# Deformable 3×3 convolution, then ternary-weight residual convolutions with normalisations

A Trainium2 kernel in raw Bass, and a series of changes to it. Each change is traced through the code, then its result is given.

Each engine runs its own instruction queue, and explicit semaphores order the queues. The four images are normalised, and each result is split into a high part `xhi` and a remainder `xlo`, both held in two image slots (`RING`). The Tensor queue computes the offset convolution from both parts; the Activation queue moves it to `omc`, Tensor transposes turn it, and the Vector queue sums the taps into `omr`. Pool and Activation build bilinear sampling weights from `omr`, and Tensor matmuls sample and combine the patches; a branch covers offsets that reach too far. The result is normalised, added to `xs`, and passed through two convolutions with ternary weights.

## The inputs

The reference program's inputs, by name, type and shape:

~~~text
x: float32 [4, 128, 32, 32]
L0_conv_w_off: float32 [27, 128, 3, 3]
L0_conv_b_off: float32 [27]
L0_conv_weight: float32 [128, 128, 3, 3]
L0_conv_bias: float32 [128]
L0_conv_gamma: float32 [128]
L0_conv_beta: float32 [128]
L1_conv_w1: float32 [128, 128, 3, 3]
L1_conv_gamma1: float32 [128]
L1_conv_beta1: float32 [128]
L1_conv_w2: float32 [128, 128, 3, 3]
L1_conv_gamma2: float32 [128]
L1_conv_beta2: float32 [128]
~~~

## The kernel

This version passes the check below. Parts that the changes do not touch are left out, as marked.

~~~python
from contextlib import ExitStack
import concourse.bass as bass
from concourse import mybir
F32 = mybir.dt.float32
F32R = mybir.dt.float32r
I32 = mybir.dt.int32
ALU = mybir.AluOpType
ACT = mybir.ActivationFunctionType
AX = mybir.AxisListType
B, C, H, W = 4, 128, 32, 32
P = 128
K = 3
TAPS = K * K
HW = H * W
OFFC = 3 * TAPS
GRP = 32
EPS = 1e-5
BIG = 512
FOLDS = 4
REACH = 2
WR, WC = 6, 19
KW = WR * WC
HALF = W // 2
COL0 = (0, W - WC)
PAIRS = (H + K - 1) // 2
CH = (PAIRS + 1) // 2
CHUNKS = B * CH
HAT = TAPS * (WR + WC)
HATS = 4
PATCHES = 4
STACK = 3 * GRP
VSLOTS = 18
WROWS = 8
WGRPS = H // WROWS
SPECULATED = 3
RING = 2
ROWS = H + 2
PW = W + 2
TR = P // W
NT = HW // P
TILES = B * NT
def build(nc, x, w_off, b_off, wd, bias, gamma, beta, w1, g1, be1, w2, g2, be2, out):
# ... lines 43 to 45 left out
    xt = nc.dram_tensor("xt", ((B * (H + K) + K) * W, 2 * P), F32).ap()
    xt_rows = xt.rearrange("(r w) c -> r w c", w=W)
    with ExitStack() as ctx:
        def sb(name, shape, dt=F32, of=None):
            return (of or ctx).enter_context(nc.sbuf_tensor(name, shape, dt))
        def sem(name):
            return ctx.enter_context(nc.semaphore(name))
# ... lines 53 to 100 left out
        with ExitStack() as own:
            sb("gap", [P, 2, 2, TAPS * P], F32, own)
            woff_raw = sb("woff_raw", [OFFC, C * TAPS], F32, own)
            woffT = sb("woffT", [P, 2, K, STACK], F32R, own)
            wd_raw = sb("wd_raw", [P, C * TAPS], F32, own)
            omc = sb("omc", [STACK, 2, ROWS * W], F32, own)
        with ExitStack() as own:
            omu = sb("omu", [P, B * H, GRP], F32, own)
            px, py, mask = (sb(n, [P, TILES, TAPS * TR], F32, own) for n in ("px", "py", "mask"))
            zany = sb("zany", [P, HW], F32, own)
# ... lines 111 to 121 left out
        PS = ctx.enter_context(nc.psum_tensor("PS", [P, 2 * B, BIG], F32))
        OFF_PS = [PS[0:STACK, 4 + m, :] for m in range(4)]
        OM_PS = [PS[:, 4 + m, 0:4 * STACK].rearrange("p (j y c) -> p j y c", j=4, y=K) for m in range(4)]
        T_PS = [PS[:, 2 * m:2 * m + 2, :].rearrange("p a (k c) -> p (a k) c", c=P) for m in range(2)]
        S_PS = PS[0:KW, 0:3, :].rearrange("p a n -> p (a n)")
        V_PS = [PS[:, 3 + 2 * u:5 + 2 * u, 0:2 * TAPS * HALF] for u in range(2)]
        O_PS = PS[:, 7, 0:WROWS * W]
        Q_PS = PS[:, 2, P:P + K * P]
        FZ_PS = [PS[:, m, 0:P] for m in range(2)]
        FO_PS = [PS[:, 2 + m, 0:P] for m in range(2)]
        x_half = [sem(f"x_half{h}") for h in range(2)]
        x_in = [sem(f"x_in{b}") for b in range(B)]
        woff_in, wd_in, w1_in, w2_in, vec_in, boff_in = (
            sem(n) for n in ("woff_in", "wd_in", "w1_in", "w2_in", "vec_in", "boff_in"))
        gps, consts, dch, pads, zeroed, tabs, tab_ok = (
            sem(n) for n in ("gps", "consts", "dch", "pads", "zeroed", "tabs", "tab_ok"))
        gn_in, gn_mean, gn_dev, gn_msq, gn_var, gn_std, gn_ok = (
            sem(n) for n in ("gn_in", "gn_mean", "gn_dev", "gn_msq", "gn_var", "gn_std", "gn_ok"))
        xhi_top, xhi_ok, xlo_ok, xlo_second, xn_ok = (sem(n) for n in ("xhi_top", "xhi_ok", "xlo_ok", "xlo_second", "xn_ok"))
        xt_mm, xthi_ok, xtlo_ok, zpad_out = sem("xt_mm"), sem("xthi_ok"), sem("xtlo_ok"), sem("zpad_out")
        xt_out = [sem(f"xt_out{b}") for b in range(B)]
        patch_in = [sem(f"patch_in{i}") for i in range(PATCHES)]
        woff_t, woff_hi, woff_ok = sem("woff_t"), sem("woff_hi"), sem("woff_ok")
        wd_t, wd_hi, wd_ok = sem("wd_t"), sem("wd_hi"), sem("wd_ok")
        off_mm, off_tail, off_sum, off_t = (sem(n) for n in ("off_mm", "off_tail", "off_sum", "off_t"))
        rep_in = [sem(f"rep_in{b}") for b in range(B)]
        mask_ok, far_in, far_t, far_ok = (sem(n) for n in ("mask_ok", "far_in", "far_t", "far_ok"))
        hat_d, hat_a, hat_ok, rowm_ok, vt_ok = (sem(n) for n in ("hat_d", "hat_a", "hat_ok", "rowm_ok", "vt_ok"))
        s_mm, shi_ok, slo_ok = sem("s_mm"), sem("shi_ok"), sem("slo_ok")
        v_mm, vhi_ok, vlo_ok = sem("v_mm"), sem("vhi_ok"), sem("vlo_ok")
        o_mm, y_ok, y_done = sem("o_mm"), sem("y_ok"), sem("y_done")
        tern_fold, tern_ex, tern_in, tern_tr, tern_rd, tern_bc, tern_th, tern_c, tern_b, tern_ok = (
            sem(n) for n in ("tern_fold", "tern_ex", "tern_in", "tern_tr", "tern_rd", "tern_bc", "tern_th",
                             "tern_c", "tern_b", "tern_ok"))
        q_t, q_ok = sem("q_t"), sem("q_ok")
        f_om, f_pos, f_xn, f_xl, f_xw, f_zmm, f_z, f_v, f_s, f_mm, f_y, f_any = (
            sem(n) for n in ("f_om", "f_pos", "f_xn", "f_xl", "f_xw", "f_zmm", "f_z", "f_v", "f_s", "f_mm", "f_y", "f_any"))
        y_norm, x1_ok = sem("y_norm"), sem("x1_ok")
        c1_mm, c2_mm = sem("c1_mm"), sem("c2_mm")
        r1_first, r1_ok, r1hi_ok, r1lo_ok = (sem(n) for n in ("r1_first", "r1_ok", "r1hi_ok", "r1lo_ok"))
        f_scaled, f_relu, out_done = (sem(n) for n in ("f_scaled", "f_relu", "out_done"))
        out_ok = [sem(f"out_ok{n}") for n in range(2 * B)]
        POOL_CHUNKS = 3
        ACT_STORES = (4, 6)
        v_bias, v_gamma, v_beta, v_g1, v_be1, v_g2, v_be2 = (vec[:, i:i + 1] for i in range(7))
        def order(n, b):
            return {GN0: min(b, 2), GN8: 3 + 2 * b, GN1: 4 + 2 * b, BN1: 3 + 2 * B, BN2: 4 + 2 * B}[n]
        IN_LOOP = [(n, b) for b in range(B - 1) for n in (GN8, GN1) if (n, b) != (GN1, B - 2)]
        def images(n, b):
            return slice(b, B if n == GN0 and b == 2 else b + 1)
# ... lines 172 to 178 left out
        def scale_of(n, b):
            return nsm[:, n, 8, b:b + 1]
        def shift_of(n, b):
            return nsm[:, n, 9, b:b + 1]
        def inner(img, b):
            r = b % RING * ROWS + 1
            return img[:, r:r + H, 1:1 + W]
        def plain(b):
            return xb[:, b, :]
        def chunk(m, n):
            return m[:, n // 2, (n % 2) * BIG:(n % 2 + 1) * BIG]
        def ychunk(n):
            return plain(n // 2)[:, (n % 2) * BIG:(n % 2 + 1) * BIG]
        def chunk_rows(img, n):
            r = n // 2 % RING * ROWS + 1 + (n % 2) * (H // 2)
            return img[:, r:r + H // 2, 1:1 + W]
        def square(a):
            return a.rearrange("p (h w) -> p h w", w=W)
        def pixels(b):
            r = (K + b * (H + K)) * W
            return xt[r:r + HW, :].rearrange("(k p) c -> p k c", p=P)
        def pairs(n):
            return 1 if n % CH == CH - 1 else 2
        def pair_no(n, u):
            return n // CH * PAIRS + 2 * (n % CH) + u
        def pairs_through(n):
            return pair_no(n, pairs(n) - 1) + 1
        def patches_through(n):
            return sum(16 * 2 * pairs(m) for m in range(n % PATCHES, n + 1, PATCHES))
        def taps_at(n, u):
            s = 4 * (n % CH) + 2 * u
            return (K, TAPS) if s == 0 else (0, 2 * K) if s == H else (0, TAPS)
        def weights_at(m, n, part):
            v = m.rearrange("k (t p) -> k t p", p=P)
            t0, t1 = PARTS[part]
            return v[:, t0:t1, :] if pairs(n) == 2 else v[:, t0:min(t1, 2 * K), 0:P // 2]
        def om_at(n, ch):
            at = (n % CH) * GRP + ch + 2 * K
            m = omr[:, n // CH, :, :, :].rearrange("p y j c -> p (y j c)")[:, at:at + K * (CH * GRP - K)]
            return m.rearrange("p (y c) -> p y c", y=K)[:, :, 0:K]
        def hat_rows(n):
            return hat[:, n % HATS, 0:TAPS * WR]
        def hat_cols(n):
            return hat[:, n % HATS, TAPS * WR:HAT]
# ... lines 223 to 237 left out
        TAP_ORDER = [[K + 1] + [k for k in range(TAPS) if k != K + 1], [k for k in range(TAPS) if k != K + 1] + [K + 1]]
        def tap_rows(h, k):
            return (1 if (h, k // K) == (0, 0) else 0), H // 2 - (1 if (h, k // K) == (1, K - 1) else 0)
        def tap_out(m, h, k):
            r0, r1 = tap_rows(h, k)
            return square(m)[:, r0:r1, :]
        def tap_in(img, b, h, k):
            r0, r1 = tap_rows(h, k)
            r = b % RING * ROWS + h * (H // 2) + k // K
            return img[:, r + r0:r + r1, k % K:k % K + W]
        PARTS = ((0, 4), (4, TAPS))
        PIECES = ((8, 7), (6, 5, 4), (3, 2), (1, 0))
        def piece_at(n, place):
            m = 2 * n + place - 5
            b, r = m // (2 * CH), m % (2 * CH)
            return (b, r // 4, r % 4) if 0 <= b < B and r < 4 * WGRPS else None
        def ends_in(n):
            p = piece_at(n, 0)
            return p[0:2] if p and p[2] == len(PIECES) - 1 else None
        PIECES_SPECULATED = sum(piece_at(n, place) is not None for n in range(SPECULATED) for place in range(2))
        assert PIECES_SPECULATED == 1
        TERN = SPECULATED
        TURNS = [TERN + m for m in (11, 12, 13, 14, 15, 20)]
        woff_sum = PS[:, 0, 0:TAPS * OFFC].rearrange("p (y x o) -> p x y o", y=K, x=K)
        def woff_part(lo):
            return woffT[:, lo, :, :].rearrange("p x (y g) -> p x y g", y=K)[:, :, :, 0:OFFC]
        block = ctx.enter_context(nc.Block())
        @block.sync
        def _(sp):
# ... lines 267 to 272 left out
            for i, v in enumerate((bias, gamma, beta, g1, be1, g2, be2)):
                sp.dma_start(vec[:, i:i + 1], v.rearrange("(c a) -> c a", a=1)).then_inc(vec_in, 16)
            sp.wait_ge(pads, 11)
            for b in range(B + 1):
                r = b * (H + K) * W
                sp.dma_start(xt[r:r + K * W, :], zpad[:, :]).then_inc(zpad_out, 16)
            def store_pixels(b):
                sp.wait_ge(xtlo_ok, b + 1)
                sp.dma_start(pixels(b), xtt[:, b % 2, :, :, :].rearrange("p k a c -> p k (a c)").bitcast(F32)).then_inc(xt_out[b], 16)
            def replicate(b):
                sp.wait_ge(mask_ok, b + 1)
                for ky in range(1, K):
                    for src, dst, j in ((0, ky * GRP, 0), (P - ky * GRP, 0, 1)):
                        n = P - ky * GRP if j == 0 else ky * GRP
                        sp.dma_start(omr[dst:dst + n, b, K - 1 - ky, j:j + H // 4, :],
                                     omr[src:src + n, b, K - 1, 0:H // 4, :]).then_inc(rep_in[b], 16)
            def fetch_patches(n):
                b = n // CH
# ... lines 291 to 322 left out
        def _(pool):
# ... lines 324 to 326 left out
            g.memset(g16[:, :], 0.125).then_inc(gps, 1)
            pool.wait_ge(gps, 3)
            g.affine_select(out=ident[:, :], in_=ident[:, :], compare_op=ALU.is_equal, fill=0.0, base=0,
                            pattern=[[-1, P]], channel_multiplier=1).then_inc(consts, 1)
            for m, n in ((g32, 4), (g16, 8)):
                v = m[:, :].rearrange("p (g n) -> p g n", n=n)
                g.affine_select(out=v, in_=v, compare_op=ALU.is_ge, fill=0.0, base=0,
                                pattern=[[-n, P // n], [0, n]], channel_multiplier=1).then_inc(gps, 1)
            pool.wait_ge(gps, 5)
            for m, n in ((g32, 4), (g16, 8)):
                v = m[:, :].rearrange("p (g n) -> p g n", n=n)
                g.affine_select(out=v, in_=v, compare_op=ALU.is_ge, fill=0.0, base=n - 1,
                                pattern=[[n, P // n], [0, n]], channel_multiplier=-1).then_inc(consts, 1)
            for img in (xhi, xlo):
                m = img[:, :, :].bitcast(F32)
                by_image = m.rearrange("p (b r) w -> p b r w", b=RING)
                for border in (by_image[:, :, 0, :], by_image[:, :, ROWS - 1, :], by_image[:, :, 1:ROWS - 1, 0:PW:PW - 1]):
                    g.memset(border, 0.0).then_inc(pads, 1)
            g.iota(ci[:, 0:1], [[0, 1]], base=0, channel_multiplier=1).then_inc(tabs, 1)
            g.iota(coli[:, :], [[-1, K], [1, WC]], base=1, channel_multiplier=0).then_inc(tabs, 1)
            g.iota(rowi[:, :], [[1, WR]], base=-2, channel_multiplier=0).then_inc(tabs, 1)
            for border in (omr[:, :, :, 0:CH:CH - 1, :].rearrange("p b y j c -> p (b y) j c"), omc[:, :, 0:W],
                           omc[:, :, (H + 1) * W:ROWS * W], omr[:, :, K - 1, 1:CH - 1, OFFC:GRP], zpad[:, :]):
                g.memset(border, 0.0).then_inc(pads, 1)
            g.memset(ones[:, :], 1.0).then_inc(consts, 1)
            g.iota(bxi[:, :], [[0, K], [1, K]], base=-1, channel_multiplier=0).then_inc(consts, 1)
            g.iota(colw[:, :], [[1, W]], base=0, channel_multiplier=0).then_inc(consts, 1)
            g.iota(byi[:, :], [[TR, NT], [1, K], [0, K], [1, TR]], base=-1, channel_multiplier=0).then_inc(consts, 1)
            for i, arrived in enumerate((w1_in, w2_in)):
                pool.wait_ge(arrived, 16)
                n = C * TAPS
                for level in range(FOLDS):
                    src = wraw[i] if level == 0 else fold[i]
                    n //= 2
                    g.tensor_tensor(fold[i][:, 0:n], src[:, 0:n], src[:, n:2 * n], ALU.add).then_inc(tern_fold, 1)
                    pool.wait_ge(tern_fold, FOLDS * i + level + 1)
                if i == 0:
                    pool.wait_ge(xn_ok, 2)
                    g.tensor_tensor(inner(xlo, 1), square(plain(1)), inner(xhi, 1), ALU.subtract).then_inc(xlo_second, 1)
            def distances(n):
                if n == 0:
                    pool.wait_ge(tab_ok, 2)
                if n % CH == 0:
                    pool.wait_ge(rep_in[n // CH], 64)
                if n >= HATS:
                    pool.wait_ge(vt_ok, n - HATS + 1)
                g.tensor_tensor(hat_rows(n).rearrange("p (y x r) -> p y x r", y=K, x=K),
                                om_at(n, 0).unsqueeze(3).to_broadcast([P, K, K, WR]),
                                rtab[:, :].unsqueeze(1).unsqueeze(1).to_broadcast([P, K, K, WR]), ALU.subtract).then_inc(hat_d, 1)
                g.tensor_tensor(hat_cols(n).rearrange("p (y x j) -> p y x j", y=K, x=K),
                                om_at(n, TAPS).unsqueeze(3).to_broadcast([P, K, K, WC]),
                                ctab[:, :, :].unsqueeze(1).to_broadcast([P, K, K, WC]), ALU.subtract).then_inc(hat_d, 1)
            def outer(n):
                pool.wait_ge(hat_d, 2 * n + 2)
                pool.wait_ge(hat_ok, n + 1)
                if n >= 2:
                    pool.wait_ge(vt_ok, n - 1)
                g.tensor_tensor(rowm[:, n % 2, :, :].rearrange("p (y x) r -> p y x r", y=K),
                                hat_rows(n).rearrange("p (y x r) -> p y x r", y=K, x=K),
                                om_at(n, 2 * TAPS).unsqueeze(3).to_broadcast([P, K, K, WR]), ALU.mult).then_inc(rowm_ok, 1)
                pool.wait_ge(rowm_ok, n + 1)
                if n >= 2:
                    pool.wait_ge(s_mm, 2 * n - 2)
                g.tensor_tensor(vt[:, n % 2, :, :].rearrange("p t (r j) -> p t r j", r=WR),
                                rowm[:, n % 2, :, :].unsqueeze(3).to_broadcast([P, TAPS, WR, WC]),
                                hat_cols(n).rearrange("p (t j) -> p t j", t=TAPS).unsqueeze(2)
                                .to_broadcast([P, TAPS, WR, WC]), ALU.mult).then_inc(vt_ok, 1)
            def add_y(b, h):
                pool.wait_ge(y_norm, b + 1)
                g.tensor_tensor(chunk(xs, 2 * b + h), chunk(xs, 2 * b + h), ychunk(2 * b + h), ALU.add).then_inc(x1_ok, 1)
            for n in range(-5, CHUNKS):
# ... lines 398 to 403 left out
            for n in range(POOL_CHUNKS):
                pool.wait_ge(f_relu, n + 1)
                g.tensor_tensor(ychunk(n), ychunk(n), chunk(xs, n), ALU.add).then_inc(out_ok[n], 1)
        @block.tensor
        def _(pe):
# ... lines 409 to 412 left out
            for k in range(TAPS):
                last = t.transpose(PS[:, 0, k * OFFC:(k + 1) * OFFC], v[:, k, :], ident[0:OFFC, 0:OFFC])
            last.then_inc(woff_t, 1)
            def turn_deformable(m):
# ... lines 417 to 422 left out
            def group_mean(n, b):
                pe.wait_ge(gn_in, order(n, b) + 1)
                t.matmul(group_sums(n, b)[0], (g16 if n == GN8 else g32)[:, :], mv[:, n, images(n, b), 0],
                         start=True, stop=True).then_inc(gn_mean, 1)
            def group_square(n, b):
                pe.wait_ge(gn_dev, order(n, b) + 1)
                t.matmul(group_sums(n, b)[1], (g16 if n == GN8 else g32)[:, :], nsm[:, n, 1, images(n, b)],
                         start=True, stop=True).then_inc(gn_msq, 1)
# ... lines 431 to 434 left out
            def turn_image(b):
                pe.wait_ge(xn_ok, b + 1)
                if b < 2:
                    pe.wait_ge(wd_ok, K)
                else:
                    pe.wait_ge(xtlo_ok, b - 1)
                for k in range(NT):
                    last = t.transpose(T_PS[b % 2][:, k, :], plain(b)[:, k * P:(k + 1) * P], ident[:, :])
                last.then_inc(xt_mm, 1)
            def offset_part(b, h, part):
                if (b, h, part) == (0, 0, 0):
                    pe.wait_ge(xhi_top, 1)
                elif not part:
                    pe.wait_ge(xhi_ok, b + 1)
                elif b == 1:
                    pe.wait_ge(xlo_second, 1)
                else:
                    pe.wait_ge(xlo_ok, b + 1 - (b > 1))
                if (b, h) == (1, 1):
                    pe.wait_ge(gn_var, order(GN0, 2) + 1)
                if b >= 2:
                    pe.wait_ge(off_sum, 2 * b + h - 3)
                r = b % RING * ROWS + 1 + h * (H // 2)
                for kx, lo in PASSES[part]:
                    last = t.matmul(OFF_PS[(2 * b + h) % 4], woffT[:, lo, kx, :], (xhi, xlo)[part][:, r:r + H // 2, kx:kx + W],
                                    start=(part, lo, kx) == (0, 0, 0), stop=(part, kx) == (1, K - 1))
                    for sums, n, at in SUMS.get((b, h, part), ()):
                        if (kx, lo) == at:
                            sums(GN0, n)
                if part:
                    last.then_inc(off_mm, 1)
            PASSES = [[(kx, lo) for lo in range(2) for kx in range(K)], [(kx, 0) for kx in range(K)]]
            def turn_offsets(b):
                if b == 0:
                    pe.wait_ge(pads, 11)
                pe.wait_ge(off_tail, 2 * b + 2)
                for step in range(K):
                    if step:
                        pe.wait_ge(off_t, 2 * (K * b + step))
                    for j in range(4):
                        for half in range(2):
                            ky = (step + half) % K
                            at = slice(ky * GRP, ky * GRP + GRP)
                            r = 4 * (4 * half + j) + ky
                            ins = t.transpose(OM_PS[(2 * b + half) % 4][:, j, ky, :], omc[at, b % 2, r * W:r * W + P], ident[at, at])
                            if j == 3:
                                ins.then_inc(off_t, 1)
            SUMS = {(0, 0, 0): ((group_mean, 1, (2, 0)), (group_square, 1, (2, 1))),
                    (0, 0, 1): ((group_mean, 2, (2, 0)),), (0, 1, 1): ((group_square, 2, (2, 0)),)}
            def offset_conv(b, h):
                for part in range(2):
                    offset_part(b, h, part)
            pe.wait_ge(woff_ok, 1)
            pe.wait_ge(pads, 6)
            for part in range(2):
                for h in range(2):
# ... lines 491 to 501 left out
            def turn_weights_out(n, part):
                pe.wait_ge(vt_ok, n + 1)
                if n:
                    pe.wait_ge(slo_ok, 2 * n - 1 + part)
                else:
                    pe.wait_ge(xtlo_ok, B)
                m = P if pairs(n) == 2 else P // 2
                for tap in range(PARTS[part][0], min(PARTS[part][1], taps_at(n, pairs(n) - 1)[1])):
                    last = t.transpose(S_PS[:, tap * P:tap * P + m], vt[0:m, n % 2, tap, :], ident[0:m, 0:m])
                last.then_inc(s_mm, 1)
# ... lines 512 to 547 left out
            def far_turn():
                pe.wait_ge(far_in, 1)
                t.transpose(PS[0:1, 2, P:2 * P], far[:, B:B + 1], ident[:, :]).then_inc(far_t, 1)
# ... lines 551 to 596 left out
                    pe.wait_ge(slo_ok, 2 * n + 4)
                    used = beside(n)
                if n + 2 < CHUNKS:
                    turn_weights_out(n + 2, 0)
                if piece_at(n, 1):
                    combine(*piece_at(n, 1))
                if n + 2 < CHUNKS:
                    if used:
                        pe.wait_ge(*used)
                    turn_weights_out(n + 2, 1)
            def conv_part(q, b, h, part, done):
                src, ready = ((xhi, xhi_ok), (xlo, xlo_ok))[part] if done is c1_mm else ((xhi, r1hi_ok), (xlo, r1lo_ok))[part]
                pe.wait_ge(ready, B + b + 1 - part if done is c1_mm else 2 * b + h + 1 + (h == 0))
                for i, k in enumerate(TAP_ORDER[part]):
                    last = t.matmul(tap_out(PS[:, 2 * b + h, :], h, k), q[:, k, :], tap_in(src, b, h, k),
                                    start=(i == 0 and part == 0), stop=(i == TAPS - 1 and part == 1))
                if part:
                    last.then_inc(done, 1)
            def convolutions():
                between = {(0, 0): [(group_mean, GN1, B - 2)],
                           (0, 1): [(group_square, GN1, B - 2), (group_mean, GN8, B - 1)],
                           (0, 2): [(group_square, GN8, B - 1)],
                           (1, 2): [(group_mean, GN1, B - 1)], (1, 3): [(group_square, GN1, B - 1)]}
                for b in range(B):
                    for m in range(4):
                        if (b, m) not in ((0, 0), (0, 1)):
                            conv_part(q1, b, m // 2, m % 2, c1_mm)
                        if b == 0 and m == 0:
                            continue
# ... lines 626 to 640 left out
            with pe.If(near == 1):
                for n in range(SPECULATED, CHUNKS):
                    slot(n)
                conv_part(q1, 0, 0, 0, c1_mm)
                for piece in range(1, len(PIECES)):
                    combine(B - 1, WGRPS - 1, piece)
                conv_part(q1, 0, 0, 1, c1_mm)
                pe.wait_ge(y_ok, WGRPS * B)
                convolutions()
# ... lines 650 to 690 left out
        def _(act):
# ... lines 692 to 694 left out
            act.wait_ge(zeroed, 2)
            act.dma_start(boffc[GRP:GRP + OFFC, :], b_off.rearrange("(c a) -> c a", a=1)).then_inc(boff_in, 16)
            a.activation(warm[:, :], warm[:, :], ACT.Sqrt)
            act.wait_ge(zeroed, 4)
# ... lines 699 to 712 left out
            def heads(n, b):
                act.wait_ge(gn_ok, order(n, b) + 1)
                if b >= RING:
                    act.wait_ge(off_mm if n == GN0 else c1_mm, 2 * (b - RING) + 2)
                parts = ((0, H // 2 + 1, xhi_top), (H // 2 + 1, H, xhi_ok)) if (n, b) == (GN0, 0) else ((0, H, xhi_ok),)
                for r0, r1, done in parts:
                    a.activation(inner(xhi, b)[:, r0:r1, :], square(xs[:, b, :])[:, r0:r1, :], ACT.Identity,
                                 bias=shift_of(n, b), scale=scale_of(n, b)).then_inc(done, 1)
            def whole(n, b):
                a.activation(plain(b), xs[:, b, :], ACT.Identity, bias=shift_of(n, b),
                             scale=scale_of(n, b)).then_inc(xn_ok, 1)
            def normalise_y(b):
                act.wait_ge(gn_ok, order(GN8, b) + 1)
                a.activation(plain(b), plain(b), ACT.Identity, bias=shift_of(GN8, b),
                             scale=scale_of(GN8, b)).then_inc(y_norm, 1)
            def tail(n):
                act.wait_ge(off_mm, n + 1)
                b, h = n // 2, n % 2
                if n == 0:
                    act.wait_ge(boff_in, 16)
                if b >= 2 and h == 0:
                    act.wait_ge(off_t, 2 * K * (b - 1))
                a.activation(omc[:, b % 2, (1 + h * (H // 2)) * W:(1 + (h + 1) * (H // 2)) * W], OFF_PS[n % 4],
                             ACT.Identity, bias=boffc[:, 0:1]).then_inc(off_tail, 1)
            def pixels_hi(b):
                act.wait_ge(xt_mm, b + 1)
                if b >= 2:
                    act.wait_ge(xt_out[b - 2], 16)
                a.activation(xtt[:, b % 2, :, 0, :], T_PS[b % 2], ACT.Copy).then_inc(xthi_ok, 1)
            def masks(b):
                act.wait_ge(off_sum, 2 * b + 2)
                v = omr[:, b, K - 1, 0:H // 4, 2 * TAPS:OFFC]
                a.activation(v, v, ACT.Sigmoid).then_inc(mask_ok, 1)
            def hats(n):
                v = hat[:, n % HATS, :]
                act.wait_ge(hat_d, 2 * n + 2)
                a.activation(v, v, ACT.Abs).then_inc(hat_a, 1)
                act.wait_ge(hat_a, n + 1)
                a.activation(v, v, ACT.Relu, scale=-1.0, bias=1.0).then_inc(hat_ok, 1)
            def weights_hi(n, part):
                act.wait_ge(s_mm, 2 * n + part + 1)
                if n >= 2:
                    act.wait_ge(v_mm, pairs_through(n - 2))
                a.activation(weights_at(shi[:, n % 2, :], n, part), weights_at(S_PS[:, 0:TAPS * P], n, part),
                             ACT.Copy).then_inc(shi_ok, 1)
# ... lines 758 to 764 left out
            def output(b, k):
                if k == 0:
                    act.wait_ge(xt_mm, b + 1)
                act.wait_ge(o_mm, len(PIECES) * (WGRPS * b + k + 1))
                a.activation(plain(b)[:, k * WROWS * W:(k + 1) * WROWS * W], O_PS, ACT.Identity, bias=v_bias).then_inc(y_ok, 1)
            def centre_weights(i):
                act.wait_ge(tern_th, 1)
                a.activation(wraw[i][:, :], wraw[i][:, :], ACT.Identity, bias=tw[:, 36 + i:37 + i]).then_inc(tern_c, 1)
            def copy_weights(i):
                act.wait_ge(q_t, i + 1)
                a.activation((q1, q2)[i // K][:, i % K * K:i % K * K + K, :],
                             Q_PS.rearrange("p (k o) -> p k o", k=K), ACT.Copy).then_inc(q_ok, 1)
# ... lines 777 to 807 left out
            def finish():
# ... lines 809 to 818 left out
                for n, hi in [(1, 1), (0, 1), (1, 0)] + [(n, hi) for n in range(2, 2 * B) for hi in (1, 0)]:
# ... lines 820 to 823 left out
                    dst, src, done = ((chunk(r1, n), PS[:, n, :], r1_ok), (chunk_rows(xhi, n), square(PS[:, n, :]), r1hi_ok))[hi]
                    a.activation(dst, src, ACT.Relu, bias=shift_of(BN1, 0), scale=scale_of(BN1, 0)).then_inc(done, 1)
                root(BN2, 0)
                act.wait_ge(gn_ok, order(BN2, 0) + 1)
# ... lines 828 to 880 left out
            with act.Else():
# ... lines 882 to 888 left out
                for q in range(4):
                    for r in range(4):
                        a.activation(omu[q * GRP:(q + 1) * GRP, :, :].rearrange("p (m r) c -> p m r c", r=4)[:, :, r, :]
                                     .rearrange("p (b j) c -> p b j c", b=B),
                                     omr[r * GRP:(r + 1) * GRP, :, K - 1, 0:H // 4, :], ACT.Copy).then_inc(f_om, 1)
                act.sem_inc(f_z, 2)
                for b in range(B):
# ... lines 896 to 921 left out
        def _(dve):
            d = nc.vector
            steps = [0]
            def link(ins):
                steps[0] += 1
                ins.then_inc(dch, 1)
                dve.wait_ge(dch, steps[0])
# ... lines 929 to 932 left out
            def small(n, b):
                return [nsm[:, n, i, images(n, b)] for i in range(10)]
            def square_plus(out, a_, c_, scratch):
                if a_.shape[-1] == 1:
                    return d.scalar_tensor_tensor(out=out, in0=a_, scalar=a_, in1=c_, op0=ALU.mult, op1=ALU.add)
                link(d.tensor_tensor(scratch, a_, a_, ALU.mult))
                return d.tensor_tensor(out, scratch, c_, ALU.add)
            def deviation(n, b):
                s = small(n, b)
                dve.wait_ge(gn_mean, order(n, b) + 1)
                d.tensor_scalar(s[4], group_sums(n, b)[0], -1.0, None, ALU.mult)
                link(d.tensor_tensor(s[0], mv[:, n, images(n, b), 0], group_sums(n, b)[0], ALU.subtract))
                square_plus(s[1], s[0], mv[:, n, images(n, b), 1], s[3]).then_inc(gn_dev, 1)
# ... lines 946 to 955 left out
            def scale_shift(n, b, weight=None, shift=None):
                s = small(n, b)
                dve.wait_ge(gn_std, order(n, b) + 1)
                if n == GN0:
                    d.tensor_scalar(s[7], group_sums(n, b)[1], EPS, -0.5, ALU.add, ALU.mult).then_inc(gn_var, 1)
                link(d.reciprocal(s[5], s[3]))
                inverse = s[5]
                if n == GN0 and b == 2:
                    link(d.tensor_tensor(s[6], s[5], s[5], ALU.mult))
                    link(d.tensor_tensor(s[1], s[6], s[7], ALU.mult))
                elif weight is None:
                    link(d.scalar_tensor_tensor(out=s[1], in0=s[5], scalar=s[5], in1=s[7], op0=ALU.mult, op1=ALU.mult))
                else:
                    inverse = s[6]
                    d.scalar_tensor_tensor(out=s[1], in0=s[5], scalar=s[5], in1=s[7], op0=ALU.mult, op1=ALU.mult)
                    link(d.tensor_scalar(s[6], s[5], weight, None, ALU.mult))
                link(d.scalar_tensor_tensor(out=s[8], in0=s[1], scalar=1.5, in1=inverse, op0=ALU.add, op1=ALU.mult))
                if weight is None:
                    d.tensor_tensor(s[9], s[4], s[8], ALU.mult).then_inc(gn_ok, 1)
                else:
                    d.scalar_tensor_tensor(out=s[9], in0=s[4], scalar=s[8], in1=shift, op0=ALU.mult,
                                           op1=ALU.add).then_inc(gn_ok, 1)
            def half_stats(n, b, h):
                src = xs[:, b, :] if n != GN8 else plain(b)
                return d.bn_stats(st[:, n, 2 * b + h, :], src[:, h * BIG:(h + 1) * BIG])
            def image_stats(n, b, last=True, halves=(0, 1)):
                for h in halves:
                    if (n, b) == (GN0, 0):
                        dve.wait_ge(x_half[h], 16)
                    ins = half_stats(n, b, h)
                link(ins)
                ins = d.bn_aggr(mv[:, n, b, :], st[:, n, 2 * b:2 * b + 2, :])
                if last:
                    ins.then_inc(gn_in, 1)
            def stats_x1(b):
                dve.wait_ge(x1_ok, 2 * b + 2)
                image_stats(GN1, b)
            def tails(n, b):
                dve.wait_ge(xn_ok, (B if n == GN1 else 0) + b + 1)
                d.tensor_tensor(inner(xlo, b), square(plain(b)), inner(xhi, b), ALU.subtract).then_inc(xlo_ok, 1)
            def weights_extreme(m):
                i = m // 2
                if m % 2 == 0:
                    dve.wait_ge((w1_in, w2_in)[i], 16)
                d.tensor_reduce(tw[:, 3 * i + 1 + m % 2:3 * i + 2 + m % 2], wraw[i][:, :], AX.X,
                                (ALU.max, ALU.min)[m % 2]).then_inc(tern_ex, 1)
# ... lines 1002 to 1014 left out
            def weights_thresholds():
# ... lines 1016 to 1025 left out
                d.tensor_tensor(lower, low, third, ALU.add)
                d.tensor_tensor(upper, top, third, ALU.subtract).then_inc(tern_th, 1)
            def below(i):
                dve.wait_ge(tern_c, i + 1)
                dve.wait_ge(tern_th, 1)
                if i:
                    dve.wait_ge(tern_ok, i)
                d.tensor_scalar(wscr[:, :], wraw[i][:, :], tw[:, 34 + i:35 + i], None, ALU.is_lt).then_inc(tern_b, 1)
            def ternary(i):
                dve.wait_ge(tern_b, i + 1)
                d.scalar_tensor_tensor(out=wraw[i][:, :], in0=wraw[i][:, :], scalar=tw[:, 32 + i:33 + i], in1=wscr[:, :],
                                       op0=ALU.is_gt, op1=ALU.subtract).then_inc(tern_ok, 1)
            def tern_step(step):
                if step < 4:
# ... lines 1040 to 1055 left out
            def reach():
                dve.wait_ge(far_t, 1)
                link(d.tensor_reduce(far[0:1, B + 1:B + 2], PS[0:1, 2, P:2 * P], AX.X, ALU.max))
                d.tensor_scalar(fari[0:1, 0:1], far[0:1, B + 1:B + 2], float(REACH), None, ALU.is_le).then_inc(far_ok, 1)
            def weights_lo(n, part):
                dve.wait_ge(shi_ok, 2 * n + part + 1)
                d.tensor_tensor(weights_at(slo[:, n % 2, :], n, part), weights_at(S_PS[:, 0:TAPS * P], n, part),
                                weights_at(shi[:, n % 2, :], n, part), ALU.subtract).then_inc(slo_ok, 1)
            def sampled_lo(n, u):
                if u >= pairs(n):
# ... lines 1066 to 1110 left out
            def finish():
# ... lines 1112 to 1120 left out
                dve.wait_ge(y_norm, B)
                d.tensor_tensor(xs[:, B - 1, :], xs[:, B - 1, :], plain(B - 1), ALU.add).then_inc(x1_ok, 2)
                stats_x1(B - 1)
                tails(GN1, B - 2)
# ... lines 1125 to 1127 left out
                tails(GN1, B - 1)
                def conv_stats(n, done):
                    for m in range(2 * B):
                        dve.wait_ge(done, m + 1)
                        ins = d.bn_stats(st[:, n, m, :], PS[:, m, :])
                    link(ins)
                    d.bn_aggr(mv[:, n, 0, :], st[:, n, :, :]).then_inc(gn_in, 1)
                conv_stats(BN1, c1_mm)
                variance(BN1, 0)
                scale_shift(BN1, 0, v_g1, v_be1)
# ... lines 1138 to 1141 left out
                for n in range(2 * B):
                    dve.wait_ge(r1_ok, n) if n else dve.wait_ge(r1_first, 2)
                    dve.wait_ge(r1hi_ok, n + 1 + (n == 0))
                    d.tensor_tensor(chunk_rows(xlo, n), square(chunk(r1, n)), chunk_rows(xhi, n), ALU.subtract).then_inc(r1lo_ok, 1)
                conv_stats(BN2, c2_mm)
                variance(BN2, 0)
# ... lines 1148 to 1155 left out
            image_stats(GN0, 0)
            deviation(GN0, 0)
            scale_shift(GN0, 0)
            dve.wait_ge(woff_hi, 1)
            d.tensor_tensor(woff_part(1), woff_sum, woff_part(0), ALU.subtract).then_inc(woff_ok, 1)
            dve.wait_ge(x_in[1], 16)
            image_stats(GN0, 1)
            deviation(GN0, 1)
            tails(GN0, 0)
            scale_shift(GN0, 1)
            for m in range(K):
                dve.wait_ge(wd_hi, m + 1)
                d.tensor_tensor(wdlo[:, K * m:K * m + K, :], PS[:, 1 + m, 0:K * P].rearrange("p (k o) -> p k o", k=K),
                                wdhi[:, K * m:K * m + K, :], ALU.subtract).then_inc(wd_ok, 1)
            for b in (2, 3):
                dve.wait_ge(x_in[b], 16)
                image_stats(GN0, b, last=b == B - 1)
            deviation(GN0, 2)
            dve.wait_ge(tabs, 3)
            d.tensor_scalar(ci[:, 1:2], ci[:, 0:1], W - 1, None, ALU.bitwise_and)
            d.tensor_scalar(ci[:, 2:3], ci[:, 0:1], 4, 1, ALU.logical_shift_right, ALU.bitwise_and)
            link(d.tensor_scalar(ci[:, 3:4], ci[:, 0:1], 5, 1, ALU.logical_shift_right, ALU.bitwise_and))
            d.tensor_copy(ctab[:, :, :].rearrange("p k j -> p (k j)"), coli[:, :])
            d.tensor_copy(rtab[:, :], rowi[:, :])
            link(d.tensor_copy(cf[:, 1:4], ci[:, 1:4]))
            link(d.scalar_tensor_tensor(out=cf[:, 0:1], in0=cf[:, 2:3], scalar=float(COL0[1]), in1=cf[:, 1:2],
                                        op0=ALU.mult, op1=ALU.subtract))
            d.tensor_scalar(ctab[:, :, :], ctab[:, :, :], cf[:, 0:1], None, ALU.add).then_inc(tab_ok, 1)
            d.tensor_scalar(rtab[:, :], rtab[:, :], cf[:, 3:4], None, ALU.subtract).then_inc(tab_ok, 1)
            scale_shift(GN0, 2)
            def pixels_lo(b):
                dve.wait_ge(xthi_ok, b + 1)
                d.tensor_tensor(xtt[:, b % 2, :, 1, :], T_PS[b % 2], xtt[:, b % 2, :, 0, :], ALU.subtract).then_inc(xtlo_ok, 1)
            def offsets(n):
                dve.wait_ge(off_t, 2 * K * (n // 2 + 1))
                d.tensor_reduce(omr[:, n // 2, K - 1, 4 * (n % 2):4 * (n % 2) + 4, 0:OFFC],
                                OM_PS[n % 4][:, :, :, 0:OFFC].rearrange("p j y c -> p j c y"), AX.X, ALU.add).then_inc(off_sum, 1)
            dve.wait_ge(pads, 11)
            pixels_lo(0)
            offsets(0)
            offsets(1)
            tails(GN0, 2)
            largest(0)
            pixels_lo(1)
            tails(GN0, 3)
            pixels_lo(2)
            offsets(2)
# ... lines 1203 to 1223 left out
            with dve.Else():
# ... lines 1225 to 1236 left out
                for b in range(B):
# ... lines 1238 to 1242 left out
                    d.tensor_tensor(x_, o[:, :, TAPS:2 * TAPS, :],
                                    bxf[:, :].unsqueeze(1).unsqueeze(3).to_broadcast([P, NT, TAPS, TR]), ALU.add)
                    d.tensor_copy(m_, o[:, :, 2 * TAPS:OFFC, :]).then_inc(f_pos, 1)
                dve.wait_ge(f_pos, 3 + B)
                dve.wait_ge(vec_in, 7 * 16)
                for b in range(B):
                    d.memset(plain(b), 0.0).then_inc(f_pos, 1)
                dve.wait_ge(f_pos, 3 + 2 * B)
                for b in range(B):
                    d.tensor_scalar(plain(b), plain(b), v_bias, None, ALU.add).then_inc(f_pos, 1)
                dve.wait_ge(f_pos, 3 + 3 * B)
                dve.sem_inc(f_y, 2)
                dve.sem_inc(f_v, 1)
                dve.sem_inc(f_any, 1)
                for b in range(B):
                    dve.wait_ge(f_xn, 2 * b + 2)
                    d.tensor_tensor(inner(xlo, 0), square(xnt[:, :]), inner(xhi, 0), ALU.subtract).then_inc(f_xl, 1)
                    dve.wait_ge(f_xl, b + 1)
                    with dve.Fori(0, TAPS) as k:
                        it = b * TAPS + k
                        done = [0]
                        def step(ins):
                            done[0] += 1
                            ins.then_inc(f_any, 1)
                            dve.wait_ge(f_any, it * 7 + 1 + done[0])
                        for j in range(NT):
                            if j >= 2:
# ... lines 1270 to 1318 left out
_INS = ["x", "L0_conv_w_off", "L0_conv_b_off", "L0_conv_weight", "L0_conv_bias", "L0_conv_gamma", "L0_conv_beta",
        "L1_conv_w1", "L1_conv_gamma1", "L1_conv_beta1", "L1_conv_w2", "L1_conv_gamma2", "L1_conv_beta2"]
def kernel(**inputs):
# ... lines 1322 to 1326 left out
    for name in _INS:
        arrays[f"in_{name}"] = a = np.ascontiguousarray(inputs[name])
        args.append(nc.dram_tensor(f"in_{name}", a.shape, mybir.dt.from_np(a.dtype), kind="ExternalInput").ap())
    out = nc.dram_tensor("out", (B, C, H, W), F32, kind="ExternalOutput").ap()
# ... lines 1331 to 1334 left out
~~~

## The check

Each version is built for the chip and then run in the instruction-level simulator with its race detector on. The run must end, and the outputs must be finite and agree with the reference within bounds. A version can fail by a data race (a PSUM bank conflict among them), a semaphore race, a deadlock, NaN or inf, wrong values, a read of memory that it has not written, or a refusal by the build. The simulator fills memory that was never written with NaN and refuses most reads of bytes that still belong to an earlier tile.

## Change 1, to the kernel above

~~~diff
--- before.py
+++ after.py
@@ -137,7 +137,7 @@
             sem(n) for n in ("gps", "consts", "dch", "pads", "zeroed", "tabs", "tab_ok"))
         gn_in, gn_mean, gn_dev, gn_msq, gn_var, gn_std, gn_ok = (
             sem(n) for n in ("gn_in", "gn_mean", "gn_dev", "gn_msq", "gn_var", "gn_std", "gn_ok"))
-        xhi_top, xhi_ok, xlo_ok, xlo_second, xn_ok = (sem(n) for n in ("xhi_top", "xhi_ok", "xlo_ok", "xlo_second", "xn_ok"))
+        xhi_top, xhi_ok, xlo_ok, xn_ok = (sem(n) for n in ("xhi_top", "xhi_ok", "xlo_ok", "xn_ok"))
         xt_mm, xthi_ok, xtlo_ok, zpad_out = sem("xt_mm"), sem("xthi_ok"), sem("xtlo_ok"), sem("zpad_out")
         xt_out = [sem(f"xt_out{b}") for b in range(B)]
         patch_in = [sem(f"patch_in{i}") for i in range(PATCHES)]
@@ -360,9 +360,6 @@
                     n //= 2
                     g.tensor_tensor(fold[i][:, 0:n], src[:, 0:n], src[:, n:2 * n], ALU.add).then_inc(tern_fold, 1)
                     pool.wait_ge(tern_fold, FOLDS * i + level + 1)
-                if i == 0:
-                    pool.wait_ge(xn_ok, 2)
-                    g.tensor_tensor(inner(xlo, 1), square(plain(1)), inner(xhi, 1), ALU.subtract).then_inc(xlo_second, 1)
             def distances(n):
                 if n == 0:
                     pool.wait_ge(tab_ok, 2)
@@ -446,10 +443,8 @@
                     pe.wait_ge(xhi_top, 1)
                 elif not part:
                     pe.wait_ge(xhi_ok, b + 1)
-                elif b == 1:
-                    pe.wait_ge(xlo_second, 1)
                 else:
-                    pe.wait_ge(xlo_ok, b + 1 - (b > 1))
+                    pe.wait_ge(xlo_ok, b + 1)
                 if (b, h) == (1, 1):
                     pe.wait_ge(gn_var, order(GN0, 2) + 1)
                 if b >= 2:
@@ -606,7 +601,7 @@
                     turn_weights_out(n + 2, 1)
             def conv_part(q, b, h, part, done):
                 src, ready = ((xhi, xhi_ok), (xlo, xlo_ok))[part] if done is c1_mm else ((xhi, r1hi_ok), (xlo, r1lo_ok))[part]
-                pe.wait_ge(ready, B + b + 1 - part if done is c1_mm else 2 * b + h + 1 + (h == 0))
+                pe.wait_ge(ready, B + b + 1 if done is c1_mm else 2 * b + h + 1 + (h == 0))
                 for i, k in enumerate(TAP_ORDER[part]):
                     last = t.matmul(tap_out(PS[:, 2 * b + h, :], h, k), q[:, k, :], tap_in(src, b, h, k),
                                     start=(i == 0 and part == 0), stop=(i == TAPS - 1 and part == 1))
@@ -1170,7 +1165,6 @@
             for b in (2, 3):
                 dve.wait_ge(x_in[b], 16)
                 image_stats(GN0, b, last=b == B - 1)
-            deviation(GN0, 2)
             dve.wait_ge(tabs, 3)
             d.tensor_scalar(ci[:, 1:2], ci[:, 0:1], W - 1, None, ALU.bitwise_and)
             d.tensor_scalar(ci[:, 2:3], ci[:, 0:1], 4, 1, ALU.logical_shift_right, ALU.bitwise_and)
@@ -1182,6 +1176,8 @@
                                         op0=ALU.mult, op1=ALU.subtract))
             d.tensor_scalar(ctab[:, :, :], ctab[:, :, :], cf[:, 0:1], None, ALU.add).then_inc(tab_ok, 1)
             d.tensor_scalar(rtab[:, :], rtab[:, :], cf[:, 3:4], None, ALU.subtract).then_inc(tab_ok, 1)
+            deviation(GN0, 2)
+            tails(GN0, 1)
             scale_shift(GN0, 2)
             def pixels_lo(b):
                 dve.wait_ge(xthi_ok, b + 1)
~~~

The change moves the computation of image 1's `xlo` from the Pool queue to the Vector queue, removes `xlo_second`, shifts `deviation(GN0, 2)` later and adjusts the `xlo_ok` counts. Two things are to be checked: whether each `xlo_ok` count in `offset_part` and `conv_part` stands for the image about to be read, and whether the new order of `deviation`, `tails` and `scale_shift` leaves no circular wait.

On the Vector queue the order is now `tails(GN0, 0)`, `tails(GN0, 1)`, `tails(GN0, 2)`, `tails(GN0, 3)`, each adding one to `xlo_ok`. Count `b + 1` in `offset_part` therefore stands for image b. The `GN1` calls start from 4 in place of 3, and `conv_part` asks for `B + b + 1` in place of `B + b`, so each second part still names its own image. Slot 1 is safe too: `heads(GN0, 3)` waits for `off_mm` at 4, which follows the wait for `xlo_ok` at 2 in `offset_part(1, 1, 1)`.

`deviation(GN0, 2)` waits for `gn_mean` at 3. `SUMS` puts that `group_mean` in `offset_part(0, 0, 1)`, which needs `xlo_ok` at 1, from `tails(GN0, 0)`, and, inside `group_mean`, `gn_in` at 3, from the `image_stats` call for image 3, both further up the Vector queue. `tails(GN0, 1)` waits for `xn_ok` at 2, built on `scale_shift(GN0, 1)`, also further up. `group_square` for `GN0, 2` sits in `offset_part(0, 1, 1)` and waits for `gn_dev` at 3, from the moved `deviation`. Of the offset matmuls, image 1's waits, `xlo_ok` at 2 and `gn_var` at 3, thus rest on image 0's alone. The count of 3 for `tabs`, now awaited ahead of `deviation(GN0, 2)`, comes from Pool iotas that stand behind no printed wait but those on `gps`, and no circle forms.

Verdict: it passes the check.

Result: the version passed the check.

## Change 2, to the kernel above

~~~diff
--- before.py
+++ after.py
@@ -731,7 +731,7 @@
                 if n == 0:
                     act.wait_ge(boff_in, 16)
                 if b >= 2 and h == 0:
-                    act.wait_ge(off_t, 2 * K * (b - 1))
+                    act.wait_ge(off_t, 2 * (b - 2) + 2)
                 a.activation(omc[:, b % 2, (1 + h * (H // 2)) * W:(1 + (h + 1) * (H // 2)) * W], OFF_PS[n % 4],
                              ACT.Identity, bias=boffc[:, 0:1]).then_inc(off_tail, 1)
             def pixels_hi(b):
~~~

The change lowers the `off_t` count that `tail` awaits before writing `omc` for images 2 and 3, from `2 * K * (b - 1)` to `2 * (b - 2) + 2`. Two things are to be checked: whether all transposes of `turn_offsets(b - 2)` have read `omc[:, b % 2]` before `tail` overwrites it, and whether the `off_mm` count awaited in `tail` follows the `off_sum` of that earlier image.

`turn_offsets` puts `.then_inc(off_t, 1)` on the j = 3 transpose of each half in each of three steps, six per image. The new count is 2 for image 2 and 4 for image 3, both reached inside `turn_offsets(0)`, before the last reads of either slot. This wait alone no longer covers the transposes of image b - 2.

The first line of `tail` is `act.wait_ge(off_mm, n + 1)`, which is 5 for `tail(4)` and 7 for `tail(6)`. `off_mm` rises once per image half, so images 0 and 1 give four. A fifth increment needs an `offset_part` with b = 2, which has passed `pe.wait_ge(off_sum, 2 * b + h - 3)` with at least 1. `off_sum` at 1 is `offsets(0)`, which waits for `off_t` at 6. A seventh increment needs b = 3 and `off_sum` at 3, which is `offsets(2)` behind `off_t` at 12.

The Trainium skill's PSUM page states that matmuls complete in program order, so the marked transposes cover the unmarked ones. Every read of the slot is finished before the activation writes it.

Verdict: it passes the check.

Result: the version passed the check.

## Change 3, on top of change 1

~~~diff
--- before.py
+++ after.py
@@ -461,7 +461,7 @@
             PASSES = [[(kx, lo) for lo in range(2) for kx in range(K)], [(kx, 0) for kx in range(K)]]
             def turn_offsets(b):
                 if b == 0:
-                    pe.wait_ge(pads, 11)
+                    pe.wait_ge(pads, 10)
                 pe.wait_ge(off_tail, 2 * b + 2)
                 for step in range(K):
                     if step:
~~~

The change lowers from 11 to 10 the `pads` count that the Tensor queue awaits in `turn_offsets(0)`. Two things are to be checked: whether both border memsets of `omc` are among the first ten increments of `pads`, and whether no later Tensor instruction depends on this wait for the memset behind the eleventh.

Pool raises `pads` in printed order: three borders each of `xhi` and `xlo` make 6, the border columns of `omr` are the seventh, `omc[:, :, 0:W]` the eighth, `omc[:, :, (H + 1) * W:ROWS * W]` the ninth, the `OFFC:GRP` channels of `omr` the tenth and `zpad` the eleventh. The Trainium skill's GPSIMD page says that a core starts the next instruction only after its share of the one before, and that an instruction completes when all eight cores are done. Ten increments therefore mean that the first ten memsets have landed. The transposes read from row `r = 4 * (4 * half + j) + ky`, four rows each, from row 0 up to rows 30 to 33, so both borders of `omc` are needed and both are covered.

The eleventh memset fills `zpad`. Its printed reader is the copy `sp.dma_start(xt[r:r + K * W, :], zpad[:, :])`, and that queue keeps its own `sp.wait_ge(pads, 11)`. The transposes of `turn_offsets` read `omc` and `ident`, not `zpad`. The Vector queue also keeps its own wait for 11, so nothing on the Tensor queue needs the last increment.

Verdict: it passes the check.

Result: the version passed the check.
